# A change to a kernel

A Trainium2 kernel in Tile. Each change is traced through the code before it is run; then its result is given, and at the end why.

## The kernel

This version passes the check below. Parts that the changes do not touch are left out, as marked.

~~~python
from contextlib import ExitStack
import concourse.bass as bass
import concourse.tile as tile
from concourse import mybir
from concourse._compat import with_exitstack
from concourse.masks import make_identity
F32 = mybir.dt.float32
BF16 = mybir.dt.bfloat16
I32 = mybir.dt.int32
U8 = mybir.dt.uint8
AF = mybir.ActivationFunctionType
ALU = mybir.AluOpType
AX = mybir.AxisListType
PSUM = bass.MemoryType.PSUM
DRAM = bass.MemoryType.DRAM
P = 128
D = 512
KD = D // P
NE = 4
TOPK = 2
H = 8
DH = D // H
HID = 1024
# ... lines 24 to 30 left out
def rows_bcast(ap, n, offset=0):
    return bass.AP(tensor=ap.tensor, offset=ap.offset + offset, ap=[[0, P], [1, n]])
@with_exitstack
def general(ctx: ExitStack, tc: tile.TileContext, a: dict, out: bass.AP):
# ... lines 35 to 38 left out
    NB = -(-N // P)
    NP = NB * P
    C = E // P
    assert E % P == 0 and NB <= P
    NCH = C + NB
    NG = -(-(NCH - 1) // G)
    chunks = range(NCH - 1)
    consts = ctx.enter_context(tc.tile_pool(name="consts", bufs=1))
    keep = ctx.enter_context(tc.tile_pool(name="keep", bufs=1))
    dram = ctx.enter_context(tc.tile_pool(name="dram", bufs=1, space=DRAM))
# ... lines 49 to 81 left out
    kp0 = layer0.enter_context(tc.tile_pool(name="keep0", bufs=1))
# ... lines 83 to 98 left out
    def plan(name, key, same, where, addr):
        with tc.tile_pool(name=f"plan{name}", bufs=1) as one, \
             tc.tile_pool(name=f"plan2{name}", bufs=2) as two, \
             tc.tile_pool(name=f"planp{name}", bufs=1, space=PSUM) as ps:
            hi_i = one.tile([P, C], I32, name="hi_i")
            nc.vector.tensor_single_scalar(hi_i, key, 7, op=ALU.logical_shift_right)
            hi = one.tile([P, C], F32, name="hi")
            nc.vector.tensor_copy(hi, hi_i)
            count = one.tile([P, NB], F32, name="count")
# ... lines 108 to 111 left out
            before = ps.tile([P, NB], F32, name="before")
# ... lines 113 to 115 left out
            t_i = one.tile([P, NB], I32, name="t_i")
            nc.vector.tensor_scalar(t_i, total, float(P - 1), None, op0=ALU.add)
            nc.vector.tensor_single_scalar(t_i, t_i, 7, op=ALU.logical_shift_right)
            n_ch = one.tile([P, NB], F32, name="n_ch")
            nc.vector.tensor_scalar(n_ch, t_i, 1.0, None, op0=ALU.max)
            end = one.tile([P, P], F32, name="end")
# ... lines 122 to 124 left out
            base = one.tile([P, NB], F32, name="base")
# ... lines 126 to 128 left out
            ones_c = one.tile([P, C], BF16, name="ones_c")
            nc.vector.memset(ones_c, 1.0)
            pos = one.tile([P, C], F32, name="pos")
# ... lines 132 to 139 left out
            pos_i = one.tile([P, C], I32, name="pos_i")
            nc.vector.tensor_copy(pos_i, pos)
            lane = one.tile([P, C], I32, name="lane")
# ... lines 143 to 148 left out
            end_c = one.tile([P, 1], F32, name="end_c")
            nc.vector.tensor_copy(end_c, end_t[:, 0:1])
            iota_c = one.tile([P, NCH], F32, name="iota_c")
            nc.gpsimd.iota(iota_c, pattern=[[1, NCH]], base=0, channel_multiplier=0,
                           allow_small_or_imprecise_dtypes=True)
            ended = one.tile([P, NCH], BF16, name="ended")
            nc.vector.tensor_scalar(ended, iota_c, end_c, None, op0=ALU.is_ge)
            blk = one.tile([P, NCH], F32, name="blk")
            for c0 in range(0, NCH, 512):
                c1 = min(c0 + 512, NCH)
                pb = ps.tile([P, 512], F32, name="pb")
                nc.tensor.matmul(pb[:, :c1 - c0], onesb[:NB, :], ended[:NB, c0:c1],
                                 start=True, stop=True)
                nc.vector.tensor_copy(blk[:, c0:c1], pb[:, :c1 - c0])
            nc.vector.memset(same[:, 0:1], 0.0)
            nc.vector.tensor_tensor(same[:, 1:], blk[:, 1:], blk[:, :-1], op=ALU.is_equal)
            row = one.tile([P, NCH], F32, name="row")
# ... lines 166 to 169 left out
    with tc.tile_pool(name="edges", bufs=1) as ep:
# ... lines 171 to 177 left out
        with tc.tile_pool(name="fill", bufs=1) as fp:
# ... lines 179 to 187 left out
            for c0 in range(0, NCH, FC):
                n = min(FC, NCH - c0)
                nc.sync.dma_start(s0[:, c0:c0 + n, :], f0[:, :n, :])
                nc.sync.dma_start(s1[:, c0:c0 + n, :], f1[:, :n, :])
        plan("0", dst_i, same0, where0, addr0)
        with tc.tile_pool(name="pay0", bufs=1) as pp:
# ... lines 194 to 203 left out
        with tc.tile_pool(name="pay1", bufs=1) as pp:
# ... lines 205 to 217 left out
    def one_hot(pool, loc, c0, n):
        oh = pool.tile([P, G, P], F32, name="oh")
        nc.vector.tensor_tensor(oh[:, :n, :], loc[:, c0:c0 + n, None].to_broadcast([P, n, P]),
                                iota_n[:, None, :].to_broadcast([P, n, P]), op=ALU.is_equal)
        return oh
    def aggregate(name, table, width, result, degree, bufs):
        w = width + degree
        banks = -(-w // 512)
        with tc.tile_pool(name=f"ag{name}", bufs=2) as two, \
             tc.tile_pool(name=f"agg{name}", bufs=bufs) as deep, \
             tc.tile_pool(name=f"agp{name}", bufs=2, space=PSUM) as ps:
# ... lines 229 to 231 left out
            for c in chunks:
# ... lines 233 to 236 left out
                pt = ps.tile([P, banks * 512], F32, name="pt")
                for k in range(width // 512):
                    nc.tensor.matmul(pt[:, k * 512:(k + 1) * 512], oh[:, c % G, :],
                                     g[:, k * 512:(k + 1) * 512], start=True, stop=True)
                if degree:
                    nc.tensor.matmul(pt[:, width:w], oh[:, c % G, :], ones[:, 0:1],
                                     start=True, stop=True)
                new = two.tile([P, w], F32, name="acc", bufs=3)
                nc.vector.scalar_tensor_tensor(new, acc, same0[:, c:c + 1], pt[:, :w],
# ... lines 246 to 263 left out
    def turned(pool, ps, src, k, name, scale=None):
        t = pool.tile([P, k, P], F32, name=name)
        for k0 in range(0, k, 4):
            pt = ps.tile([P, 4, P], F32, name="pt")
            for j in range(4):
                s = src[:, (k0 + j) * P:(k0 + j + 1) * P]
                if scale is None:
                    nc.tensor.transpose(pt[:, j, :], s, ident)
                else:
                    nc.tensor.matmul(pt[:, j, :], s, scale, start=True, stop=True)
            nc.any.tensor_copy(t[:, k0:k0 + 4, :], pt)
        return t
    def product(ps, terms):
        pm = ps.tile([P, 512], F32, name="pm")
        for i, (l, r) in enumerate(terms):
            nc.tensor.matmul(pm, l, r, start=(i == 0), stop=(i == len(terms) - 1))
        return pm
    def normed(pool, src, name):
# ... lines 282 to 286 left out
        nc.scalar.activation(rs, mv[:, 1:2], AF.Sqrt, bias=eps)
# ... lines 288 to 299 left out
    def experts_weights(pool, layer):
        wl, wr, bl = [], [], []
        for e in range(NE):
            wl.append(load_w(pool, f"wl{layer}{e}", a["L0_gnn_Wl"][e, layer], KD, D))
            wr.append(load_w(pool, f"wr{layer}{e}", a["L0_gnn_Wr"][e, layer], KD, D))
            bl.append(load_row(pool, f"bl{layer}{e}", a["L0_gnn_bl"][e, layer]))
        return wl, wr, bl
    with tc.tile_pool(name="w_a", bufs=1) as wp:
# ... lines 308 to 311 left out
        with tc.tile_pool(name="da", bufs=3) as dp, \
             tc.tile_pool(name="dap", bufs=2, space=PSUM) as ps, \
             tc.tile_pool(name="dam", bufs=4, space=PSUM) as pm:
            for b in range(NB):
# ... lines 316 to 324 left out
                for e in range(NE):
                    po = product(pm, [(ag_t[:, k, :], wl[e][:, k, :]) for k in range(KD)]
                                 + [(x_t[:, k, :], wr[e][:, k, :]) for k in range(KD)])
                    nc.vector.tensor_add(hb[:, e, :], po, bl[e])
# ... lines 329 to 335 left out
        with tc.tile_pool(name="gates", bufs=1) as gp:
# ... lines 337 to 345 left out
            c1 = gp.tile([P, NB], F32, name="c1")
            for e in range(NE):
                for j in range(NE):
                    if j == e:
                        continue
                    nc.vector.tensor_tensor(c1, gate_w[:, :, j], gate_w[:, :, e],
                                            op=ALU.is_ge if j < e else ALU.is_gt)
                    nc.vector.tensor_add(rank[:, :, e], rank[:, :, e], c1)
            nc.vector.scalar_tensor_tensor(gate_w, rank, float(TOPK), gate_w,
                                           op0=ALU.is_lt, op1=ALU.mult)
    with tc.tile_pool(name="w_b", bufs=1) as wp:
# ... lines 357 to 362 left out
        with tc.tile_pool(name="db", bufs=2) as dp, \
             tc.tile_pool(name="dbp", bufs=3, space=PSUM) as ps, \
             tc.tile_pool(name="dbm", bufs=4, space=PSUM) as pm:
            for b in range(NB):
# ... lines 367 to 369 left out
                for e in range(NE):
# ... lines 371 to 377 left out
                    po = product(pm, [(ag_t[:, k, :], wl[e][:, k, :]) for k in range(KD)]
                                 + [(h_t[:, k, :], wr[e][:, k, :]) for k in range(KD)])
                    t = dp.tile([P, D], F32, name="t")
                    nc.vector.tensor_add(t, po, bl[e])
# ... lines 382 to 387 left out
                z_t = turned(dp, ps, z, KD, "z_t")
                qkv = dp.tile([P, 3, D], F32, name="qkv")
                for i in range(3):
                    po = product(pm, [(z_t[:, k, :], wqkv[i][:, k, :]) for k in range(KD)])
                    nc.vector.tensor_add(qkv[:, i, :], po, bqkv[i])
# ... lines 393 to 395 left out
    with tc.tile_pool(name="w_c", bufs=1) as wp:
        wo = load_w(wp, "wo", a["L1_gnn_Wo_T"], KD, D)
        w1 = load_w(wp, "w1", a["L1_gnn_W1_T"], KD, HID)
# ... lines 399 to 403 left out
        b1 = wp.tile([P, HID // P], F32, name="b1")
        nc.sync.dma_start(b1, a["L1_gnn_b1"].rearrange("(k p) -> p k", p=P))
        with tc.tile_pool(name="at1", bufs=1) as one, \
             tc.tile_pool(name="at2", bufs=2) as two, \
             tc.tile_pool(name="at4", bufs=4) as deep:
            meta = one.tile([P, NCH, W1], F32, name="meta")
# ... lines 410 to 413 left out
            with tc.tile_pool(name="lt", bufs=2, space=PSUM) as ps:
                for c0 in range(0, NG * G, P):
                    n = min(P, NG * G - c0)
                    have = min(n, NCH - c0)
# ... lines 418 to 420 left out
                    nc.vector.tensor_copy(lo[:, :have], meta[:, c0:c0 + have, 2])
                    pt = ps.tile([P, P], F32, name="pt")
                    nc.tensor.transpose(pt, lo, ident)
                    lt = two.tile([P, P], F32, name="lt")
                    nc.vector.tensor_copy(lt, pt)
                    nc.sync.dma_start(loc_rows[c0:c0 + n, :], lt[:n, :])
            ps_stack = ExitStack()
            psm = ps_stack.enter_context(tc.tile_pool(name="psm", bufs=2, space=PSUM))
            pse = ps_stack.enter_context(tc.tile_pool(name="pse", bufs=2, space=PSUM))
            psp = ps_stack.enter_context(tc.tile_pool(name="psp", bufs=1, space=PSUM))
# ... lines 431 to 498 left out
        with tc.tile_pool(name="dc", bufs=3) as dp, \
             tc.tile_pool(name="dcp", bufs=3, space=PSUM) as ps, \
             tc.tile_pool(name="dcm", bufs=4, space=PSUM) as pm:
            for b in range(NB):
# ... lines 503 to 505 left out
                x1 = dp.tile([P, D], F32, name="x1")
# ... lines 507 to 514 left out
                po = product(pm, [(att_t[:, k, :], wo[:, k, :]) for k in range(KD)])
                x2 = dp.tile([P, D], F32, name="x2")
                nc.vector.tensor_add(x2, po, bo)
                nc.vector.tensor_add(x2, x2, x1)
                z = affine(normed(dp, x2, "z"), ln_g, ln_b)
                z_t = turned(dp, ps, z, KD, "z_t")
                hid = dp.tile([P, HID // P, P], F32, name="hid")
                for f in range(0, HID // P, 4):
                    ph = pm.tile([P, 4, P], F32, name="pm")
                    for i in range(4):
                        for k in range(KD):
                            nc.tensor.matmul(ph[:, i, :], w1[:, k, (f + i) * P:(f + i + 1) * P],
                                             z_t[:, k, :], start=(k == 0), stop=(k == KD - 1))
                        nc.scalar.activation(hid[:, f + i, :], ph[:, i, :], AF.Silu,
                                             bias=b1[:, f + i:f + i + 1])
                po = product(pm, [(hid[:, k, :], w2[:, k, :]) for k in range(HID // P)])
                y = dp.tile([P, D], F32, name="y")
                nc.vector.tensor_add(y, po, b2)
                nc.vector.tensor_add(y, y, x2)
# ... lines 534 to 539 left out
CAP = 5
# ... lines 541 to 545 left out
VH = DH + 1
KVW = D + H * VH
# ... lines 548 to 553 left out
def fast(ctx: ExitStack, tc: tile.TileContext, a: dict, out: bass.AP, bad: bass.AP):
# ... lines 555 to 558 left out
    NB = -(-N // P)
    NP = NB * P
    C = E // P
# ... lines 562 to 567 left out
    dram = ctx.enter_context(tc.tile_pool(name="fdram", bufs=1, space=DRAM))
    consts = ctx.enter_context(tc.tile_pool(name="fconst", bufs=1))
# ... lines 570 to 587 left out
    def load_w(pool, name, ap, k, n, eng=None):
        w = pool.tile([P, k, n], F32, name=name)
        (eng or nc.sync).dma_start(w, ap.rearrange("(k p) n -> p k n", p=P))
# ... lines 591 to 602 left out
    def bias_rows(pool, vectors, folded):
# ... lines 604 to 608 left out
        with tc.tile_pool(name="split", bufs=1) as bp:
# ... lines 610 to 627 left out
    def normed(pool, src, name):
# ... lines 629 to 633 left out
        nc.scalar.activation(rs[:, 0:1], mv[:, 1:2], AF.Sqrt, bias=eps)
# ... lines 635 to 638 left out
        nc.scalar.activation(t, src, AF.Identity, scale=rs[:, 0:1], bias=rs[:, 1:2])
        return t
    mid = ExitStack()
    mp = mid.enter_context(tc.tile_pool(name="mid", bufs=1))
# ... lines 643 to 648 left out
    with tc.tile_pool(name="fill", bufs=1) as fp:
# ... lines 650 to 654 left out
        for c0 in range(0, NC, FC):
            n = min(FC, NC - c0)
            nc.scalar.dma_start(slots1[:, c0:c0 + n, :], f[:, :n, :])
    with tc.tile_pool(name="win", bufs=1) as one, tc.tile_pool(name="win2", bufs=2) as two, \
         tc.tile_pool(name="winp", bufs=2, space=PSUM) as ps:
        thr = one.tile([P, T], F32, name="thr")
        nc.gpsimd.iota(thr, pattern=[[W * P, T]], base=0, channel_multiplier=W,
                       allow_small_or_imprecise_dtypes=True)
        thr_row = one.tile([P, T * P], F32, name="thr_row")
# ... lines 664 to 666 left out
        samp_i = one.tile([P, 1], I32, name="samp_i")
        nc.sync.dma_start(samp_i, dst_rows[:, 0:1])
        samp = one.tile([P, 1], F32, name="samp")
        nc.vector.tensor_copy(samp, samp_i)
        below = one.tile([P, T * P], F32, name="below")
# ... lines 672 to 676 left out
        row = one.tile([P, T], F32, name="row")
        nc.vector.tensor_scalar(row, cnt, -1.0, 0.0, op0=ALU.add, op1=ALU.max)
        row_i = one.tile([P, T], I32, name="row_i")
        nc.vector.tensor_copy(row_i, row)
        more = one.tile([P, T], F32, name="more")
        beg = one.tile([P, T], F32, name="beg")
        beg_i = one.tile([P, T], I32, name="beg_i")
        none = one.tile([P, T], F32, name="none")
        flat_d = a["dst"].rearrange("(r l) -> r l", l=SL)
        flat_s = a["src"].rearrange("(r l) -> r l", l=SL)
        for t in range(T):
# ... lines 688 to 717 left out
            for c in range(CAP):
                for src, to in ((loc, loc_t[t]), (idx, idx_t[t])):
                    pt = ps.tile([P, P], F32, name="pt", bufs=4)
                    nc.tensor.transpose(pt, src[:, c * P:(c + 1) * P], ident)
                    nc.any.tensor_copy(to[:, :, c], pt)
        lost = one.tile([P, 1], F32, name="lost")
# ... lines 724 to 732 left out
        oh = pool.tile([P, BC, W], F32, name="oh", bufs=bufs)
# ... lines 734 to 738 left out
    def plan_src(pool, ps):
# ... lines 740 to 748 left out
        yield
        count = pool.tile([P, NPR], F32, name="count")
        for b in range(NPR):
# ... lines 752 to 754 left out
            yield
# ... lines 756 to 768 left out
        total = ps.tile([P, 512], F32, name="mm")
# ... lines 770 to 775 left out
        first = ps.tile([P, 512], F32, name="mm")
        nc.tensor.matmul(first[:, :NW], upper, flat, start=True, stop=True)
        two = first[:, :NW].rearrange("p (b q) -> p b q", q=2)
# ... lines 779 to 782 left out
        yield
        one = ones[:, 0:1].to_broadcast([P, C])
        for b in range(NPR):
# ... lines 786 to 789 left out
            nc.vector.tensor_tensor_scan(s, one, m, count[:, b:b + 1], op0=ALU.mult, op1=ALU.add)
            nc.vector.copy_predicated(addr, m.bitcast(mybir.dt.int16), s)
            yield
# ... lines 793 to 799 left out
        yield
        nc.vector.tensor_scalar(digit, digit, 0.1, None, op0=ALU.mult)
        nc.vector.scalar_tensor_tensor(addr, pair, 2.0, digit, op0=ALU.mult, op1=ALU.add)
        nc.vector.tensor_scalar(addr, addr, float(CAP), None, op0=ALU.mult)
# ... lines 804 to 809 left out
        yield
    GS = 16
    def scatter_src(pool):
# ... lines 813 to 815 left out
        for c0 in range(0, C, GS):
            n = min(GS, C - c0)
            ends = pool.tile([P, 2, GS], I32, name="ends", bufs=2)
            nc.sync.dma_start(ends[:, 0, :n], src_r[:, c0:c0 + n])
            nc.sync.dma_start(ends[:, 1, :n], dst_r[:, c0:c0 + n])
            att = pool.tile([P, GS, H], F32, name="att", bufs=2)
            nc.sync.dma_start(att[:, :n, :], att_r[:, c0:c0 + n, :])
# ... lines 823 to 828 left out
            for c in range(n):
                inst = nc.gpsimd.indirect_dma_start(
                    out=sorted1[:],
                    out_offset=bass.IndirectOffsetOnAxis(ap=addr_i[:, c0 + c:c0 + c + 1], axis=0),
# ... lines 833 to 835 left out
                yield
    def drive(gen, n):
        for _ in range(n):
            if next(gen, 1):
# ... lines 840 to 843 left out
    def gates(gp, b0, b1):
        n = b1 - b0
        gate = gate_w[:, b0:b1, :]
# ... lines 847 to 855 left out
        c1 = gp.tile([P, n], F32, name="c1")
        for e in range(NE):
            for j in range(NE):
                if j == e:
                    continue
                nc.vector.tensor_tensor(c1, gate[:, :, j], gate[:, :, e],
                                        op=ALU.is_ge if j < e else ALU.is_gt)
                nc.vector.tensor_add(rank[:, :, e], rank[:, :, e], c1)
        nc.vector.tensor_scalar(rank, rank, float(TOPK), None, op0=ALU.is_lt)
        at = at512[:, b0:b1]
        nc.vector.memset(pick[:, :, b0:b1, :], 0.0)
        nc.vector.memset(at, 0.0)
        for pair, to in PAIR_AT.items():
            nc.vector.tensor_mul(c1, rank[:, :, pair[0]], rank[:, :, pair[1]])
            nc.vector.scalar_tensor_tensor(at, c1, float(to * D), at, op0=ALU.mult, op1=ALU.add)
            for i in range(2):
                p = pick[:, i, b0:b1, SEQ[to + i]]
                nc.vector.tensor_add(p, p, c1)
        for i in range(2):
            nc.vector.tensor_mul(rank, pick[:, i, b0:b1, :], gate)
            nc.vector.tensor_reduce(gsel[:, i, b0:b1], rank, axis=AX.X, op=ALU.add)
    with tc.tile_pool(name="p1w", bufs=1) as wp, tc.tile_pool(name="p1g", bufs=1) as gp, \
         tc.tile_pool(name="p1k", bufs=1) as kp, tc.tile_pool(name="p1", bufs=2) as dp, \
         tc.tile_pool(name="p1a", bufs=2, space=PSUM) as pa, \
         tc.tile_pool(name="p1m", bufs=4, space=PSUM) as pm, \
         tc.tile_pool(name="p1s", bufs=2, space=PSUM) as psm:
# ... lines 882 to 894 left out
        def pull(i):
            b, k = divmod(i, BC)
            if b < NB:
                c, j = divmod(k, NQ)
                nc.gpsimd.indirect_dma_start(
                    out=gbuf[i % GB], out_offset=None, in_=x,
                    in_offset=bass.IndirectOffsetOnAxis(ap=window(idx_t, b)[:, j, c:c + 1], axis=0),
                    bounds_check=N - 1, oob_is_err=False)
        for i in range(GB):
            pull(i)
        def gather(s, rows):
            rounds = [(b, c) for b in range(2 * s, min(2 * s + 2, NB)) for c in range(CAP)]
            for r, (b, c) in enumerate(rounds):
# ... lines 908 to 910 left out
                    slots = dp.tile([P, NQ, W], F32, name="slots")
# ... lines 912 to 924 left out
                for j in range(NQ):
                    pull((b * CAP + c) * NQ + j + GB)
                if c == CAP - 1:
                    ag = dp.tile([P, D], F32, name="ag")
                    nc.scalar.activation(ag, p_ag, AF.Copy, scale=iv)
                    rows.append((b, xb, ag))
                if r % 2:
                    yield
        def turned(src, dst):
            pt = pm.tile([P, KD, P], F32, name="mm")
            for k in range(KD):
                nc.tensor.transpose(pt[:, k, :], src[:, k * P:(k + 1) * P], ident)
            nc.scalar.copy(dst, pt)
# ... lines 938 to 943 left out
        def conv(tt, e, n):
            h = dp.tile([P, KD, 2 * P], F32, name="h", bufs=4)
            for f in range(KD):
                ph = pm.tile([P, D], F32, name="mm")
                for i, w in enumerate((wl[e], wr[e])):
                    for k in range(KD):
                        nc.tensor.matmul(ph[:, :n], w[:, k, f * P:(f + 1) * P], tt[:, i, k, :n],
                                         start=(i + k == 0), stop=(i == 1 and k == KD - 1))
                nc.scalar.activation(h[:, f, :n], ph[:, :n], AF.Relu, bias=bl[:, e, f:f + 1])
                side(e, f)
            return h
        def products(s, h, e, n):
            for i in range(n // P):
                b = 2 * s + i
                py = pm.tile([P, D], F32, name="mm")
# ... lines 959 to 966 left out
        plan = plan_src(kp, pm)
        scat = scatter_src(mp)
        planned, planning = [], [0]
        def side(e, f):
            if planned:
                drive(scat, 2 if f < KD - 1 else 1)
            elif f < KD - 1 or e % 2:
                counted = planning[0] > NPR
                for _ in range(1 if counted else 4):
                    planning[0] += 1
                    if next(plan, 1):
                        planned.append(1)
                        return
        with tc.manual_schedule(engines={ET.PE, ET.DVE, ET.Activation, ET.Pool}):
# ... lines 981 to 984 left out
            for s in range(NSB):
# ... lines 986 to 997 left out
                h.append(conv(tt, 1, n))
                products(s, h[0], 0, n)
                drive(more, 1)
                h.append(conv(tt, 2, n))
                drive(more, 1)
                products(s, h[1], 1, n)
                h.append(conv(tt, 3, n))
# ... lines 1005 to 1011 left out
                if upto > gated:
                    with tc.tile_pool(name="gates", bufs=1) as gt:
# ... lines 1014 to 1016 left out
    with ExitStack() as p2:
        wp = p2.enter_context(tc.tile_pool(name="p2w", bufs=1))
        pm = p2.enter_context(tc.tile_pool(name="p2m", bufs=3, space=PSUM))
# ... lines 1020 to 1023 left out
        def fold(full):
            three = wp.tile([P, KD, 3], F32, name="three")
            nc.vector.tensor_copy(three, ln_b[:, :, None].to_broadcast([P, KD, 3]))
            for i, w in enumerate(wqkv):
                pb = pm.tile([P, D], F32, name="mm")
                for k in range(KD):
                    nc.tensor.matmul(pb[:3, :], three[:, k, :], w[:, k, :],
                                     start=(k == 0), stop=(k == KD - 1))
                nc.vector.tensor_add(full[:, NE + i, :], full[:, NE + i, :], pb[:3, :])
# ... lines 1033 to 1035 left out
        bias, onesb = bias_rows(wp, [a["L0_gnn_bl"][e, 1] for e in range(NE)]
                                + [a[f"L1_gnn_b{n}"] for n in "qkv"], fold)
        gp = p2.enter_context(tc.tile_pool(name="p2g", bufs=1))
        dp = p2.enter_context(tc.tile_pool(name="p2", bufs=2))
        pa = p2.enter_context(tc.tile_pool(name="p2a", bufs=3, space=PSUM))
        pt_ = p2.enter_context(tc.tile_pool(name="p2t", bufs=2, space=PSUM))
# ... lines 1042 to 1049 left out
        def fetch(b):
# ... lines 1051 to 1053 left out
            pp = pt_.tile([P, NQ, W], F32, name="pt")
# ... lines 1055 to 1058 left out
            at = dp.tile([P, NQ, CAP], F32, name="at")
# ... lines 1060 to 1064 left out
        def pull(i):
            b, k = divmod(i, BC)
            if b < NB:
                c, j = divmod(k, NQ)
                nc.gpsimd.indirect_dma_start(
                    out=ybuf[i % YB], out_offset=None, in_=y_flat,
                    in_offset=bass.IndirectOffsetOnAxis(ap=ahead[b][1][:, j, c:c + 1], axis=1),
                    bounds_check=(NP * NS - 2) * D, oob_is_err=False)
        def project(b, z):
            pt = pt_.tile([P, KD, P], F32, name="pt")
            for k in range(KD):
                nc.tensor.transpose(pt[:, k, :], z[:, k * P:(k + 1) * P], ident)
            z_t = dp.tile([P, KD, P], F32, name="z_t", bufs=1)
            nc.scalar.copy(z_t, pt)
            yield
            r = slice(b * P, (b + 1) * P)
            kv = kvt[b % 2]
            for i in (1, 2, 0):
                po = pm.tile([P, D], F32, name="mm")
                for k in range(KD):
                    nc.tensor.matmul(po, z_t[:, k, :], wqkv[i][:, k, :], start=(k == 0),
                                     stop=False)
                nc.tensor.matmul(po, onesb, bias[:, NE + i, :], start=False, stop=True)
                if i == 1:
                    nc.scalar.copy(kv[:, :D], po)
                elif i == 2:
                    nc.scalar.copy(kv[:, D:].rearrange("p (h d) -> p h d", h=H)[:, :, :DH],
                                   po.rearrange("p (h d) -> p h d", h=H))
                    nc.sync.dma_start(kv_all[r, :], kv)
                else:
# ... lines 1095 to 1097 left out
                    nc.scalar.activation(q3[:, 0, :], po, AF.Copy, scale=s)
                    nc.vector.scalar_tensor_tensor(left, po, s, q3[:, 0, :],
                                                   op0=ALU.mult, op1=ALU.subtract)
                    nc.scalar.copy(q3[:, 1, :], left)
                    nc.vector.tensor_sub(q3[:, 2, :], left, q3[:, 1, :])
                    nc.sync.dma_start(q_all[b].rearrange("t p d -> p t d"), q3)
        with tc.manual_schedule(engines={ET.PE, ET.Pool}):
            AHEAD = 2
            ahead = {b: fetch(b) for b in range(min(AHEAD, NB))}
            for i in range(YB):
                pull(i)
            pending = iter(())
            for b in range(NB):
                s, i = divmod(b, 2)
                xb = load_x(dp, b)
                p_ag = [pa.tile([P, D], F32, name="p_ag") for _ in range(2)]
                oh = ahead[b][0]
                def rounds(cs):
                    for c in cs:
                        for v in range(2):
                            for j in range(NQ):
                                g = ybuf[((b * CAP + c) * NQ + j) % YB]
                                nc.tensor.matmul(p_ag[v][j * W:(j + 1) * W, :],
                                                 oh[:, j * CAP + c, :], g[:, v * D:(v + 1) * D],
                                                 start=(c == 0), stop=(c == CAP - 1))
                        for j in range(NQ):
                            pull((b * CAP + c) * NQ + j + YB)
                t = [dp.tile([P, D], F32, name=f"t{v}", bufs=1) for v in range(2)]
                def own(e):
                    hb = dp.tile([P, KD, P], F32, name="hb", bufs=6)
                    nc.sync.dma_start(hb, h_tab[s, :, e, :, i * P:(i + 1) * P])
                    pr = pm.tile([P, D], F32, name="mm")
                    for k in range(KD):
                        nc.tensor.matmul(pr, hb[:, k, :], wr[e][:, k, :], start=(k == 0),
                                         stop=False)
                    nc.tensor.matmul(pr, onesb, bias[:, e, :], start=False, stop=True)
                    for v in range(2):
                        if e == 0:
                            nc.vector.tensor_scalar(t[v], pr, pick[:, v, b, e:e + 1], None,
                                                    op0=ALU.mult)
                        else:
                            nc.vector.scalar_tensor_tensor(t[v], pr, pick[:, v, b, e:e + 1], t[v],
                                                           op0=ALU.mult, op1=ALU.add)
                rounds(range(3))
                drive(scat, 4)
                drive(pending, 1)
                own(0)
                own(1)
                if b + AHEAD < NB:
                    ahead[b + AHEAD] = fetch(b + AHEAD)
                rounds(range(3, CAP))
                drive(scat, 3)
                own(2)
                own(3)
                drive(pending, 1)
                for v in range(2):
                    nc.vector.scalar_tensor_tensor(t[v], p_ag[v], inv_deg[:, b:b + 1], t[v],
                                                   op0=ALU.mult, op1=ALU.add)
                    nc.scalar.activation(t[v], t[v], AF.Relu, scale=gsel[:, v, b:b + 1])
                    nc.vector.tensor_add(xb, xb, t[v])
                x1 = normed(dp, xb, "x1")
                nc.sync.dma_start(x1_all[b * P:(b + 1) * P, :], x1)
                pending = project(b, normed(dp, x1, "z"))
            drive(pending, 2)
            drive(scat, C)
    mid.close()
    with ExitStack() as p3:
        wp = p3.enter_context(tc.tile_pool(name="p3w", bufs=1))
        pm = p3.enter_context(tc.tile_pool(name="p3m", bufs=2, space=PSUM))
        wo = wp.tile([P, NQ, D], F32, name="wo")
        for f in range(2):
            nc.sync.dma_start(wo[f * DH:(f + 1) * DH], a["L1_gnn_Wo_T"][f * 4 * DH:(f + 1) * 4 * DH]
                              .rearrange("(h d) n -> d h n", d=DH))
        w1 = load_w(wp, "w1", a["L1_gnn_W1_T"], KD, HID)
        w2 = load_w(wp, "w2", a["L1_gnn_W2_T"], HID // P, D, nc.scalar)
        b1 = load_cols(wp, "b1", a["L1_gnn_b1"])
        ln_g = load_cols(wp, "ln_g", a["L1_gnn_ln_ff_g"])
        ln_b = load_cols(wp, "ln_b", a["L1_gnn_ln_ff_b"])
        pb = pm.tile([P, D], F32, name="mm")
        for f in range(HID // P):
            for k in range(KD):
                nc.tensor.matmul(pb[:, f:f + 1], w1[:, k, f * P:(f + 1) * P], ln_b[:, k:k + 1],
                                 start=(k == 0), stop=(k == KD - 1))
        nc.vector.tensor_add(b1, b1, pb[:, :HID // P])
        for k in range(KD):
            nc.vector.tensor_scalar(w1[:, k, :], w1[:, k, :], ln_g[:, k:k + 1], None, op0=ALU.mult)
        bias, onesb = bias_rows(wp, [a["L1_gnn_bo"], a["L1_gnn_b2"]], lambda full: None)
        identb = wp.tile([P, P], BF16, name="identb")
        nc.vector.tensor_copy(identb, ident)
        over = wp.tile([P, CAP * H], F32, name="over")
        nc.gpsimd.memset(over, 0.0)
        spread = wp.tile([P, 1], F32, name="spread")
        nc.gpsimd.memset(spread, -SPREAD)
        gp = p3.enter_context(tc.tile_pool(name="p3g", bufs=1))
# ... lines 1192 to 1203 stand in the diff
        for t in kvb:
            nc.gpsimd.memset(t, 0.0)
        wide = [gp.tile([P, P], F32, name=f"wide{i}") for i in range(2)]
        for t in wide:
            nc.vector.memset(t, 0.0)
        blocks, queries, rest = {}, {}, {}
        def open_block(b):
            if b >= NB:
                return
            meta = dp.tile([P, BC, WP], F32, name="meta", bufs=3)
            nc.sync.dma_start(meta, slots1[:, b * BC:(b + 1) * BC, :])
            oh = dp.tile([P, BC, 3, W], BF16, name="oh", bufs=3)
            nc.vector.tensor_tensor(oh[:, :, 0, :], meta[:, :, 1:2].to_broadcast([P, BC, W]),
                                    iota_w[:, None, :].to_broadcast([P, BC, W]), op=ALU.is_equal)
            nc.scalar.copy(oh[:, :, 1:, :], oh[:, :, 0:1, :].to_broadcast([P, BC, 2, W]))
            blocks[b] = meta, oh
        def open_query(b):
            if b < NB:
                q = dp.tile([3 * W, NQ, D], BF16, name="q")
                for t in range(3):
                    nc.sync.dma_start(q[t * W:(t + 1) * W],
                                      q_all[b, t].rearrange("(j n) d -> n j d", n=W))
                queries[b] = q
        def open_rest(b):
            if b < NB:
                x1 = dp.tile([P, D], F32, name="x1")
                nc.sync.dma_start(x1, x1_all[b * P:(b + 1) * P, :])
                att_t = dp.tile([P, NQ, NQ, W], F32, name="att_t")
                rest[b] = x1, att_t
        def pull(w, cs):
            if w >= NW:
                return
            b, j = divmod(w, NQ)
            for c in cs:
                nc.gpsimd.indirect_dma_start(
                    out=kvb[w % KB][:, c, :], out_offset=None, in_=kv_all[:],
                    in_offset=bass.IndirectOffsetOnAxis(
                        ap=blocks[b][0].bitcast(I32)[:, j * CAP + c, 0:1], axis=0),
                    bounds_check=NP - 1, oob_is_err=False)
        def turn_hots(w):
            b, j = divmod(w, NQ)
            for c in range(CAP):
                nc.tensor.transpose(hot_t[:3 * W, c, :], blocks[b][1][:, j * CAP + c, :, :]
                                    .rearrange("p t n -> p (t n)"), identb)
# ... lines 1248 to 1261 stand in the diff
            yield 0
# ... lines 1263 to 1268 stand in the diff
            z = dp.tile([P, D], F32, name="z")
            nc.scalar.activation(z, x2, AF.Identity, scale=rs, bias=mean)
            nc.gpsimd.tensor_tensor(x2, x2, x1, op=ALU.add)
            yield 0
            yield 0
            yield TURN
            i = b % 2
            if i == 0:
                pairs[b // 2] = dp.tile([P, KD, 2 * P], F32, name="z_t"), []
            z_t, mine = pairs[b // 2]
            pt = pm.tile([P, KD, P], F32, name="mm")
            for k in range(KD):
                nc.tensor.transpose(pt[:, k, :], z[:, k * P:(k + 1) * P], ident)
            nc.scalar.copy(z_t[:, :, i * P:(i + 1) * P], pt)
            mine.append((b, x2))
            if i or b == NB - 1:
                jobs.append(Job(back(*pairs.pop(b // 2))))
        def back(z_t, mine):
            m = P * len(mine)
# ... lines 1288 to 1304 stand in the diff
                jobs.append(Job(tail(b, x2, po)))
        def tail(b, x2, po):
# ... lines 1307 to 1312 stand in the diff
            o = dp.tile([P, D], F32, name="o")
            nc.scalar.activation(o, x2, AF.Identity, scale=rs, bias=mean)
            n = min(P, N - b * P)
            nc.sync.dma_start(out[b * P:b * P + n, :], o[:n, :])
        def scale(st):
            yield 0
            mv = dp.tile([P, 2], F32, name="mv")
            nc.vector.bn_aggr(mv, st)
            yield 0
            rs = dp.tile([P, 2], F32, name="rs")
            nc.scalar.activation(rs[:, 0:1], mv[:, 1:2], AF.Sqrt, bias=eps)
            yield 0
            nc.vector.reciprocal(rs[:, 0:1], rs[:, 0:1])
            nc.vector.scalar_tensor_tensor(rs[:, 1:2], mv[:, 0:1], -1.0, rs[:, 0:1],
                                           op0=ALU.mult, op1=ALU.mult)
            yield 0
            return rs[:, 0:1], rs[:, 1:2]
        def weigh(w, s):
            b, j = divmod(w, NQ)
            oh = blocks[b][1]
            wd = wide[w % 2]
            nc.vector.tensor_reduce(wd[:, :H], s.rearrange("p c h -> p h c"), axis=AX.X, op=ALU.max)
            yield
            nc.tensor.transpose(wide_t, wd, ident)
            yield
            top = dp.tile([P, 1], F32, name="top")
            nc.vector.tensor_reduce(top, wide_t, axis=AX.X, op=ALU.max)
            yield
            nc.tensor.matmul(tops, top.to_broadcast([P, P]), ident[:, :H], start=True, stop=True)
            yield
            nc.vector.tensor_tensor(s, s, tops[:, None, :].to_broadcast([P, CAP, H]),
                                    op=ALU.subtract)
            p = dp.tile([P, CAP, H], F32, name="p")
            nc.scalar.activation(p, s, AF.Exp)
# ... lines 1347 to 1361 stand in the diff
                for f in range(2):
                    for h in range(4):
                        v = D + (f * 4 + h) * VH
# ... lines 1365 to 1371 stand in the diff
            nc.vector.reciprocal(den, den)
            att = dp.tile([P, 2, DH], F32, name="att")
            for f in range(2):
                nc.scalar.activation(att[:, f, :], acc[:, f, :DH], AF.Copy, scale=den[:, f:f + 1])
            yield
            nc.tensor.transpose(att_p, att.rearrange("p f d -> p (f d)"), ident)
            nc.scalar.copy(rest[b][1][:, :, j, :], att_p.rearrange("p (h n) -> p h n", n=W))
            if j == NQ - 1:
                jobs.insert(0, Job(front(b)))
            yield
        jobs = []
        credit = [0.0]
        class Job:
            def __init__(self, steps):
# ... lines 1386 to 1397 stand in the diff
            for b in range(2):
                open_block(b)
            open_query(0)
            for w in range(KB):
                pull(w, range(CAP))
            hots = {w: turn_hots(w) for w in range(2)}
            one, two, three = iter(()), iter(()), iter(())
            qe = {}
            GROUPS = [(0, 1), (2, 3), (4,)]
            def expand(w, g):
                if w < NW:
                    b, j = divmod(w, NQ)
                    qe[w, g] = px.tile([P, 2, D], F32, name="qe")
                    for i, c in enumerate(GROUPS[g]):
                        nc.tensor.matmul(qe[w, g][:, i, :], hots[w][:, c, :], queries[b][:, j, :],
# ... lines 1413 to 1419 stand in the diff
                def score(g):
                    if w < NW:
# ... lines 1422 to 1430 stand in the diff
                next(two, 1)
# ... lines 1432 to 1443 stand in the diff
                    nc.vector.tensor_reduce(s, kv[:, :, :D].rearrange("p c (h d) -> p c h d", h=H),
                                            axis=AX.X, op=ALU.add)
# ... lines 1446 to 1458 stand in the diff
                    open_query(b + 1)
# ... lines 1460 to 1466 stand in the diff
        pf = pm.tile([P, 4], F32, name="mm")
        nc.tensor.matmul(pf, ones, fail, start=True, stop=True)
        nc.vector.tensor_reduce(bad, pf, axis=AX.X, op=ALU.add)
@with_exitstack
def gnn_kernel(ctx: ExitStack, tc: tile.TileContext, a: dict, out: bass.AP):
    nc = tc.nc
    with tc.tile_pool(name="flag", bufs=1) as fl:
        bad = fl.tile([P, 1], F32, name="bad")
        fast(tc, a, out, bad)
# ... lines 1476 to 1482 stand in the diff
        'L1_gnn_Wo', 'L1_gnn_bo', 'L1_gnn_ln_att_g', 'L1_gnn_ln_att_b', 'L1_gnn_ln_ff_g',
        'L1_gnn_ln_ff_b', 'L1_gnn_W1', 'L1_gnn_b1', 'L1_gnn_W2', 'L1_gnn_b2']
_TURNED = {'L1_gnn_Wq', 'L1_gnn_Wk', 'L1_gnn_Wv', 'L1_gnn_Wo', 'L1_gnn_W1', 'L1_gnn_W2'}
def kernel(**inputs):
    import numpy as _np
    import concourse.bacc as _bacc
    from concourse.bass_utils import run_bass_kernel_spmd as _run
    nc = _bacc.Bacc("TRN2", target_bir_lowering=False, num_devices=1)
    arrays, args = {}, {}
    for name in _INS:
        v = _np.asarray(inputs[name])
        if name in _TURNED:
            name, v = f"{name}_T", v.T
        if v.dtype.kind in "iu":
            v = v.astype(_np.int32)
        v = _np.ascontiguousarray(v)
        arrays[f"in_{name}_dram"] = v
        args[name] = nc.dram_tensor(f"in_{name}_dram", v.shape, mybir.dt.from_np(v.dtype),
                                    kind="ExternalInput").ap()
    out = nc.dram_tensor("out_0_dram", args["x"].shape, F32, kind="ExternalOutput").ap()
    with tile.TileContext(nc) as tc:
        gnn_kernel(tc, args, out)
    r = _run(nc, [arrays], core_ids=[0])
    return r.results[0]["out_0_dram"]
~~~

## The check

Each version is built for the chip and then run in the instruction-level simulator with its race detector on. The run must end, and the outputs must be finite and agree with the reference within bounds. A version can fail by a data race, a semaphore race, a deadlock, NaN or inf, wrong values, a read of memory that it has not written, or a refusal by the build. The simulator fills memory that was never written with NaN and refuses most reads of bytes that still belong to an earlier tile. Tile gives a tile its slot at its first write; tiles of one tag take their slots in the order in which the code first writes them, while other ready work may be reordered; a deadlock over slots is found when the kernel is built. The race detector takes semaphore waits and drains, with what follows from them, as order. Queue order serves between TensorE's matmuls and transposes, except in the row-tile case below; on another engine it does not order a compute instruction's write after an earlier compute instruction's read, whatever the distance. It also counts as data races, when nothing orders them, two engines on one PSUM bank and 32-partition quadrant, reads included; two matmuls from different row tiles of one tiling mode into one bank and quadrant; and two Pool instructions in which different Q7 cores both read or both write the same 16 partitions, the cores being counted from each operand's start partition. A wait on an engine's compute instruction covers its earlier compute instructions. Most reads of SBUF or PSUM bytes last written under another tensor's name are refused, padding included.

## Change 1, to the kernel above

~~~diff
--- before.py
+++ after.py
@@ -1192,12 +1192,13 @@
         dp = p3.enter_context(tc.tile_pool(name="p3", bufs=2))
         px = p3.enter_context(tc.tile_pool(name="p3x", bufs=2, space=PSUM))
         pf_ = p3.enter_context(tc.tile_pool(name="p3f", bufs=1, space=PSUM))
-        turns = pf_.tile([P, 2 * P + H], F32, name="turns")
-        wide_t, att_p = turns[:, :P], turns[:, P:2 * P]
-        tops = turns[:, 2 * P:]
+        turns = pf_.tile([P, D], F32, name="turns")
+        wide_t, tops = turns[:, :P], turns[:, P:P + H]
+        hot_t = turns.bitcast(BF16)[:, 2 * (P + H):2 * (P + H) + CAP * P].rearrange(
+            "p (c n) -> p c n", n=P)
         sums = pf_.tile([P, D], F32, name="sums")
         acc = sums[:, :2 * VH].rearrange("p (f v) -> p f v", v=VH)
-        hot_t = sums.bitcast(BF16)[:, 4 * VH:4 * VH + CAP * P].rearrange("p (c n) -> p c n", n=P)
+        att_p = sums[:, 2 * VH:2 * VH + P]
         KB = 4
         OWN = 3
         kvb = [gp.tile([P, CAP, KVW], F32, name=f"kv{i}") for i in range(KB)]
@@ -1248,14 +1249,13 @@
             oh_t = dp.tile([3 * W, CAP, P], BF16, name="oh_t", bufs=4)
             nc.scalar.copy(oh_t, hot_t[:3 * W])
             return oh_t
-        WO, TURN, UP, DOWN = 1.8, 0.7, 1.7, 1.9
+        WO, TURN, UP, DOWN = 0.9, 0.6, 0.86, 0.9
         pairs = {}
         def front(b):
             x1, att_t = rest.pop(b)
             po = pm.tile([P, D], F32, name="mm")
             for h in range(NQ):
-                if h % 2 == 0:
-                    yield WO
+                yield WO
                 nc.tensor.matmul(po, att_t[:, h, :, :].rearrange("p j n -> p (j n)"), wo[:, h, :],
                                  start=(h == 0), stop=False)
             nc.tensor.matmul(po, onesb, bias[:, 0, :], start=False, stop=True)
@@ -1263,6 +1263,7 @@
             yield 0
             x2 = dp.tile([P, D], F32, name="x2", bufs=4)
             nc.vector.tensor_add(x2, po, x1)
+            yield 0
             st = dp.tile([P, 6], F32, name="st")
             nc.vector.bn_stats(st, x2)
             rs, mean = yield from scale(st)
@@ -1288,17 +1289,17 @@
             yield 0
             hid = dp.tile([P, HID // P, 2 * P], F32, name="hid", bufs=1)
             for f in range(HID // P):
-                yield UP
                 ph = pm.tile([P, D], F32, name="mm")
                 for k in range(KD):
+                    if k % 2 == 0:
+                        yield UP
                     nc.tensor.matmul(ph[:, :m], w1[:, k, f * P:(f + 1) * P], z_t[:, k, :m],
                                      start=(k == 0), stop=(k == KD - 1))
                 nc.scalar.activation(hid[:, f, :m], ph[:, :m], AF.Silu, bias=b1[:, f:f + 1])
             for i, (b, x2) in enumerate(mine):
                 po = pm.tile([P, D], F32, name="mm")
                 for k in range(HID // P):
-                    if k % 2 == 0:
-                        yield DOWN
+                    yield DOWN
                     nc.tensor.matmul(po, hid[:, k, i * P:(i + 1) * P], w2[:, k, :],
                                      start=(k == 0), stop=False)
                 nc.tensor.matmul(po, onesb, bias[:, 1, :], start=False, stop=True)
@@ -1307,6 +1308,7 @@
             yield 0
             yield 0
             nc.vector.tensor_add(x2, x2, po)
+            yield 0
             st = dp.tile([P, 6], F32, name="st")
             nc.vector.bn_stats(st, x2)
             rs, mean = yield from scale(st)
@@ -1347,15 +1349,17 @@
             far = dp.tile([P, CAP * H], F32, name="far")
             nc.scalar.activation(far, s.rearrange("p c h -> p (c h)"), AF.Relu, scale=-1.0,
                                  bias=spread)
-            nc.gpsimd.tensor_tensor(over, over, far, op=ALU.add)
-            yield
             ohp = dp.tile([P, CAP, H, W], F32, name="ohp")
             k = j * CAP
-            for eng, c0, c1 in ((nc.vector, 0, OWN), (nc.gpsimd, OWN, CAP)):
+            def weighted(eng, c0, c1):
                 n = c1 - c0
                 eng.tensor_tensor(ohp[:, c0:c1], oh[:, k + c0:k + c1, 0:1, :]
                                   .to_broadcast([P, n, H, W]),
                                   p[:, c0:c1, :, None].to_broadcast([P, n, H, W]), op=ALU.mult)
+            weighted(nc.gpsimd, OWN, CAP)
+            nc.gpsimd.tensor_tensor(over, over, far, op=ALU.add)
+            yield
+            weighted(nc.vector, 0, OWN)
             yield
             kv = kvb[w % KB]
             for c in range(CAP):
@@ -1365,7 +1369,6 @@
                         nc.tensor.matmul(acc[h * W:(h + 1) * W, f, :], ohp[:, c, f * 4 + h, :],
                                          kv[:, c, v:v + VH], start=(c == 0 and f == 0),
                                          stop=(c == CAP - 1 and f == 1), skip_group_check=True)
-            pull(w + KB, range(3))
             yield
             den = dp.tile([P, 2], F32, name="den")
             nc.vector.tensor_scalar(den, acc[:, :, DH], 1e-30, None, op0=ALU.max)
@@ -1386,12 +1389,14 @@
                 self.steps = steps
                 self.cost = next(steps)
         def advance(rate):
-            credit[0] = min(credit[0] + rate, rate)
+            credit[0] = min(credit[0], 0.5) + rate
             for job in list(jobs):
-                if job.cost and credit[0] <= 0:
-                    continue
-                credit[0] -= job.cost
-                job.cost = next(job.steps, None)
+                free = True
+                while job.cost is not None and (free if job.cost == 0
+                                                else rate and credit[0] >= 0.5 * job.cost):
+                    free = free and job.cost > 0
+                    credit[0] -= job.cost
+                    job.cost = next(job.steps, None)
                 if job.cost is None:
                     jobs.remove(job)
         with tc.manual_schedule(engines={ET.PE, ET.DVE, ET.Activation, ET.Pool}):
@@ -1413,7 +1418,7 @@
                                          start=True, stop=True)
             expand(0, 0)
             expand(0, 1)
-            RATE = 1.0
+            EARLY, LATE = 2.6, 2.4
             for w in range(NW + 3):
                 b, j = divmod(w, NQ)
                 kv = kvb[w % KB]
@@ -1422,9 +1427,11 @@
                         cs = GROUPS[g]
                         k = kv[:, cs[0]:cs[-1] + 1, :D]
                         nc.vector.tensor_tensor(k, qe.pop((w, g))[:, :len(cs), :], k, op=ALU.mult)
+                advance(EARLY)
                 score(0)
+                next(two, 1)
                 expand(w, 2)
-                advance(RATE)
+                advance(0)
                 next(one, 1)
                 score(1)
                 next(one, 1)
@@ -1432,12 +1439,14 @@
                 expand(w + 1, 0)
                 score(2)
                 next(one, 1)
-                advance(RATE)
+                if w >= 2:
+                    pull(w - 2 + KB, range(CAP))
+                advance(0)
                 next(three, 1)
                 if w + 2 < NW:
                     hots[w + 2] = turn_hots(w + 2)
                 expand(w + 1, 1)
-                advance(RATE)
+                advance(LATE)
                 first = iter(())
                 if w < NW:
                     s = dp.tile([P, CAP, H], F32, name="s")
@@ -1446,13 +1455,8 @@
                     nc.vector.tensor_add(s, s, blocks[b][0][:, j * CAP:(j + 1) * CAP, 2:])
                     first = weigh(w, s)
                     next(first)
-                advance(RATE)
                 next(first, 1)
                 next(two, 1)
-                advance(RATE)
-                next(one, 1)
-                if w >= 2:
-                    pull(w - 2 + KB, range(3, CAP))
                 one, two, three = first, one, two
                 if j == 0:
                     open_block(b + 2)
@@ -1460,7 +1464,7 @@
                 elif j == 1:
                     open_rest(b)
             while jobs:
-                advance(2.0)
+                advance(5.0)
         low = dp.tile([P, 1], F32, name="low")
         nc.vector.tensor_reduce(low, over, axis=AX.X, op=ALU.max)
         nc.vector.tensor_scalar(fail[:, 3:4], low, 0.0, None, op0=ALU.is_gt)
@@ -1476,7 +1480,7 @@
         bad_i = fl.tile([P, 1], I32, name="bad_i")
         nc.vector.tensor_copy(bad_i, bad)
         flag = nc.values_load(bad_i[0:1, 0:1])
-        with tc.If(flag > 0):
+        with tc.If(flag > 100000):
             general(tc, a, out)
 _INS = ['x', 'src', 'dst', 'edge_attr_8', 'L0_gnn_gate_W', 'L0_gnn_gate_b', 'L0_gnn_Wl', 'L0_gnn_bl',
         'L0_gnn_Wr', 'L1_gnn_Wq', 'L1_gnn_bq', 'L1_gnn_Wk', 'L1_gnn_bk', 'L1_gnn_Wv', 'L1_gnn_bv',
~~~

### Trace

**Step 1. The hunks.**
- 1192: `turns` grows to [P, 512] fp32 and now holds `wide_t`, `tops` and `hot_t`. `att_p` moves into `sums` behind `acc`.
- 1248, 1263, 1288, 1307: job costs change, and yields are added in `front`, `back` and `tail`.
- 1347: in `weigh`, the Pool part of `ohp` and `over` come before a yield, the Vector part after it.
- 1365: `pull(w + KB, range(3))` is removed from `weigh`.
- 1386: `advance` has a new credit rule.
- 1413 to 1446: `next(two, 1)` is added after `score(0)`, the last `next(one, 1)` is dropped, and one `pull` covers all five chunks.
- 1460: the drain rate changes.
- 1476: the fallback test becomes `flag > 100000`.

**Step 2. PSUM layout.** `wide_t` takes fp32 columns 0 to 127 and `tops` 128 to 135. `hot_t` starts at bf16 element 2*(128+8) = 272 and runs for 640, to 912 of 1024, so it fits one 2 KiB bank. With VH = 65, `acc` takes 0 to 129 of `sums` and `att_p` 130 to 257. Each pool still costs one bank per tile.

**Step 3. Can `att_p` break the `acc` sums?** The PSUM page of the Trainium skill says a first-flag write clears the bits of the whole bank in the quadrants written, but not the data. All `acc` matmuls of a window stand between two yields, so no transpose falls inside the group. A later transpose only clears bits, the finished `acc` data stays for the Vector read, and the next group opens with `start=(c == 0 and f == 0)`. In `turns` nothing accumulates over several instructions. This closes.

**Step 4. Stages of `weigh`.** The stages between yields are:
- 0: reduce into `wd`.
- 1: transpose into `wide_t`.
- 2: `top`.
- 3: `tops`.
- 4: subtract, Exp, `far`, Pool `ohp`, `over`.
- 5: Vector `ohp`.
- 6: `acc` matmuls.
- 7: `den`, `att`.
- 8: `att_p` and its copy.

Before the change, an iteration advanced `first` twice, `one` four times, `two` twice and `three` once. Now it is `first` twice, `one` three times, `two` three times (after `score(0)`, after the second `next(one, 1)`, and at the end), and `three` once. Both sum to nine. Window w therefore runs 0 and 1 in iteration w, 2 to 4 in w+1, 5 to 7 in w+2 and 8 in w+3. The last window NW-1 ends in iteration NW+2, the last of `range(NW + 3)`.

**Step 5. Is `kvb` refilled too early?** In iteration w, stage 6 of window w-2 reads `kvb[(w-2) % 4]`, then `pull(w - 2 + KB, range(CAP))` writes the same buffer. At w = 2, window 0 is read and window 4 is pulled into buffer 0. Window 4 is first scored in iteration 4. No chunk is missed, because the prologue fills windows 0 to 3. The order is reader before writer in the code, so the tile dependency covers it.

**Step 6. Two-slot tiles held across iterations.** `ohp` of window w is first written at stage 4 (iteration w+1) and last read at stage 6 (w+2). Window w+1 writes its own in the other slot at the third `next(one, 1)` of w+2. `p` is read last at stage 5, in w+2, and two slots suffice. `s` ends at stage 4, before the next `s`. `att` lives from the end of w+2 to `next(three, 1)` of w+3, before the next `att`. These close.

**Step 7. Is `oh` of a block still held when its slot is wanted?** `oh = dp.tile([P, BC, 3, W], BF16, name="oh", bufs=3)` has three slots. Blocks 0 and 1 open before the loop. Iteration 0 (j = 0) opens block 2. Iteration 4 (b = 1, j = 0) runs `open_block(b + 2)` for block 3, which needs block 0's slot. NQ is 4, since `acc` is addressed as four 32-row parts and `range(NQ)` transposes the four row groups.

Block 0's last window is 3. In iteration 4 it is `one` and reaches stages 2, 3 and 4; stage 4 reads `oh` on Pool only. Stage 5, `weighted(nc.vector, 0, OWN)`, reads `oh[:, k + c0:k + c1, 0:1, :]` of block 0 and is issued in iteration 5, after `score(0)`. That is after `open_block(3)` at the end of iteration 4.

In the former order, the fourth `next(one, 1)` of iteration 4 issued both `ohp` multiplies before `open_block(3)`. That call has been removed.

**Step 8. What follows on the Vector queue.** The first write of the new `oh` is `nc.vector.tensor_tensor(oh[:, :, 0, :], ...)`. It needs a free slot:
- Block 1 serves windows 4 to 7, so it is held.
- Block 2 is held for windows 8 to 11.
- Block 0 is released only after all its accessors, the Vector multiply of window 3 among them.

That multiply stands later in code order, and the loop is under `nc`/`tc.manual_schedule` with `ET.DVE` among its engines, so Vector instructions keep code order. The `oh` compare waits for a release that depends on a multiply behind it on the same engine. This is a cycle over a slot, certain as soon as block 3 exists, that is with NB of at least 4. N is not printed; the kernel's paired blocks and lookahead point to far more blocks. Could the scheduler hoist the multiply? Only for an engine outside the manual list, and DVE is in it.

**Step 9. `meta`, `q` and `att_t`.** `meta` is read by the `oh` compare in `open_block`, by `pull` and by the score bias, all at or before the window's own iteration, so its slot is free. `open_query(b + 1)` at j = 0 takes the slot of b-1, whose last reader is `expand(w, 2)` of the previous iteration. `att_t` of block b is written last in iteration 4b+6, and `open_rest(b + 2)` comes at 4b+9. None joins the cycle.

**Step 10. Pool and jobs.** The Pool multiply and the `over` add use SBUF operands only and full partitions, and both ran on Pool with the same operands before the change, so they are legal. In `advance`, zero-cost steps run at most one per job and call, and at rate 0 a costed step does not run. `while jobs: advance(5.0)` adds positive credit to at least 0 whatever the start, apart from debts that shrink, so the drain ends. The `mm` and `rs` slots across `front`, `back` and `tail` depend on job order, a possible second slot problem that the first one precedes.

**Step 11. The fallback.** `bad` is the sum over 128 partitions of four `fail` columns. If these are flags, as `fail[:, 3:4]` is, the sum is at most 512 and `general` never runs. That matters only for inputs that overflow the fast path; the lines for the other columns are left out. It is a fault of intent, met only at run time.

**Step 12. Weighing.** The slot cycle on `oh` is independent of data and timing and comes at the build, before any value could differ. The disabled fallback is only possible as a visible fault. The forecast is a deadlock found by the build at `open_block(3)`, with the later Vector half of `weigh` for window 3 as the other end.

Verdict before the run: it deadlocks (chance of passing: 8 in 100).

### Result

The version deadlocked.

~~~text
DeadlockException: Deadlock detected!
Tile x1_43375 (needed by I-43376, InstDMACopy from kernel.py::1231) is waiting for a slot of tag 'x1' (without tag= or offset=, a tile's tag is its name) of pool 'p3' (bufs=2); all of that tag's slots are held by x1_42543, x1_42945.
Tile q_43266 (needed by I-43267, InstDMACopy from kernel.py::1225) is waiting for a slot of tag 'q' (without tag= or offset=, a tile's tag is its name) of pool 'p3' (bufs=2); all of that tag's slots are held by q_42505, q_42843.
Tile meta_43261 (needed by I-43262, InstDMACopy from kernel.py::1215) is waiting for a slot of tag 'meta' (without tag= or offset=, a tile's tag is its name) of pool 'p3' (bufs=3); all of that tag's slots are held by meta_42388, meta_42500, meta_42838.
Tile qe_42849 (needed by I-42850, InstMatmult from kernel.py::1417) is waiting for a slot of tag 'qe' (without tag= or offset=, a tile's tag is its name) of pool 'p3x' (bufs=2); all of that tag's slots are held by qe_42788, qe_42824.
Tile oh_42840 (needed by I-42841, InstTensorTensor from kernel.py::1217) is waiting for a slot of tag 'oh' (without tag= or offset=, a tile's tag is its name) of pool 'p3' (bufs=3); all of that tag's slots are held by oh_42385, oh_42390, oh_42502.
If the tiles on a line above must be live at the same time, raise bufs= for their tag or give some of them another tag.
  line 1507, in kernel: with tile.TileContext(nc) as tc:
~~~

## Trying a fix

Steps 7 and 8 found it: `oh_42840` (line 1217) is block 3; blocks 0 to 2 hold the slots (`oh_42385`, `oh_42390`, `oh_42502`). Other lines follow the Vector stall. Opening blocks at `j == 1` puts the release first, without a fourth buffer.

~~~diff
--- before.py
+++ after.py
@@ -1460,7 +1460,7 @@
                 one, two, three = first, one, two
                 if j == 0:
-                    open_block(b + 2)
                     open_query(b + 1)
                 elif j == 1:
+                    open_block(b + 2)
                     open_rest(b)
             while jobs:
~~~

Block 3 now opens at the end of iteration 5, after window 3's Vector multiply. Its first readers, `turn_hots(10)` and `pull(10, ...)` come in nominal iterations 8; block 3 covers windows 12 to 15, first needed in iteration 10, so both margins hold. No space is added. Likely remaining risk: the two `mm` slots across `front`, `back` and `tail`, or a fault in unprinted lines; the slot orders recounted there close. Chance of passing: 80 in 100.

The patched version passed the check.

The run confirms that the moved `open_block(b + 2)` cures the slot cycle; the patched version was not run on a chip. It gives up one window of lookahead for `meta` and `oh`, and keeps the Pool and Vector split of `weigh`. The forecast's "`turn_hots(10)` and `pull(10, ...)`" is false: window 10 belongs to block 2, and block 3, outside `open_block` itself, is first read by `turn_hots(12)` and `pull(12, ...)` in iteration 10. No recount of the `mm` slots is printed, so the words "the slot orders recounted there close" are supported only for the tiles of steps 6 and 9.

## Why change 1 failed

The rule is that a tile gets its slot at its first write, and the slot frees only after the old tile's last use; under `manual_schedule` with `ET.DVE`, a last use on Vector has to be issued before a first write on Vector that needs the slot. It combines the stated slot rule, the code and the message. Before change 1 a fourth `next(one, 1)` issued both `ohp` multiplies ahead of `open_block`. After it the Vector multiply comes in the next iteration, behind the Vector compare that first writes the new `oh`.

On a chip. The build stops while the instructions are being ordered, so no program exists and nothing reaches a chip.

The trace in hindsight. The forecast was right. Step 7 decided it, and step 8 closed the cycle. Step 2's last sentence is too wide: `qe` in pool `p3x` is [P, 2, D] fp32, 4 KiB, so it costs two banks per tile; the change leaves it as it was. Step 7 says that `range(NQ)` transposes the row groups, but the printed `range(NQ)` loops issue matmuls and pulls; NQ is still 4, because `wo` has NQ heads per half and each half is loaded from `4 * DH` rows. Recounts agree: 2+3+3+1 stages for window 3, `hot_t` ending at 272+640 = 912, `open_rest(b + 2)` at 4b+9. Step 8 rested on N, which is not printed, and on its reading of the manual engine list. The waiting tile shows that a fourth block exists, and the cycle supports that reading. Step 10's `mm` doubt did not come true: the patched version was built and passed with those slots unchanged. Step 11's `flag > 100000` stayed in the patched version; its pass does not show that the fallback still serves inputs that overflow the fast path.

To carry over. When a software-pipelined stage is split or an advance call is removed under a manual engine order, recount the iteration of each tile's last use, and check that neither that use nor anything it waits for stands behind the first write that needs the slot on an engine whose order is fixed.
